# A change to a kernel

A Trainium2 kernel in raw Bass. Each change is traced through the code before it is run; then its result is given, and at the end why.

## The inputs

From the reference program:

~~~python
kernel_name = 'mk_xattn_ffn_d1_seqx_r4_7d5f06'
~~~

The reference program's inputs, by name, type and shape:

~~~text
x: float32 [32, 256, 256]
ctx_1024: float32 [32, 256, 256]
mask_BxS2_bf0: bool [32, 256]
L0_xattn_Wq: float32 [256, 1024]
L0_xattn_Wk: float32 [256, 1024]
L0_xattn_Wv: float32 [256, 1024]
L0_xattn_Wo: float32 [1024, 256]
L0_xattn_bo: float32 [256]
L0_ffn_router_w: float32 [32, 256]
L0_ffn_router_b: float32 [32]
L0_ffn_weights1: float32 [32, 256, 64]
L0_ffn_bias1: float32 [32, 64]
L0_ffn_weights2: float32 [32, 64, 256]
L0_ffn_bias2: float32 [32, 256]
~~~

## The kernel

This version passes the check below. Parts that the changes do not touch are left out, as marked.

~~~python
import numpy as np
import concourse.bass as bass
import concourse.mybir as mybir
F32 = mybir.dt.float32
F32R = mybir.dt.float32r
BF16 = mybir.dt.bfloat16
I32 = mybir.dt.int32
U32 = mybir.dt.uint32
U8 = mybir.dt.uint8
ALU = mybir.AluOpType
ACT = mybir.ActivationFunctionType
AX = mybir.AxisListType
B, N, D, H, DH = 32, 256, 256, 16, 64
INNER = H * DH
E, FH_ = 32, 64
PAIRS = H // 2
STEPS = B * PAIRS
TOK = B * N
PAGE = 128
PAGES = (TOK - (E - 1) + PAGE - 1) // PAGE + (E - 1)
ROW = 260
C_MEAN, C_RSTD, C_ID, C_EXP = 256, 257, 258, 259
GRP = 5
NRT, NFW, NFX, NFO = 24, 3, 4, 8
NFH = 3
NGRP = PAGES // GRP
PRE0 = -(-(E + 1) // GRP)
ROUND = 1.5 * 2.0 ** 23 * PAGE
WARM = 15
PG = 15
FLT_MAX = float(np.finfo(np.float32).max)
EPS = 1e-5
ITEMS = [("v", 1, 0), ("xT", 0, 1), ("v", 2, 0), ("v", 3, 0), None, ("v", 0, 1), ("x2T", 0, -1), None]
AHEAD = 3
SPLIT_ROWS = B - 2
K_LG = 15
SLOTS = 4
NXR = 3
FIRST, LAST = -13, STEPS + 20
def later(b):
    return 5 if b < SPLIT_ROWS - 1 else 2 if b < SPLIT_ROWS else 0
def items_of(i):
    row, k = i // PAIRS, i % PAIRS
    out = []
    if 0 <= i + AHEAD < STEPS:
        out.append(("qk", (i + AHEAD) // PAIRS, (i + AHEAD) % PAIRS))
    if i == -1:
        out.append(("v", 0, 0))
    elif ITEMS[k] and i != -3:
        kind, idx, ahead = ITEMS[k]
        out.append((kind, row + ahead, idx))
    out += [("lg", b, 0) for b in range(B) if i == PAIRS * b + K_LG + later(b)]
    return [it for it in out if 0 <= it[1] < B]
def attention_ffn_kernel(nc, x, ctx, mask, wq, wk, wv, wo, bo, rwt, rb, w1, w2, b1, out):
# ... lines 55 to 60 left out
    with ExitStack() as c:
        def sb(name, shape, dt=F32):
            return c.enter_context(nc.sbuf_tensor(name, shape, dt))
        def sem(name):
            return c.enter_context(nc.semaphore(name))
        pages = nc.dram_tensor("pages", [PAGES * PAGE, ROW], F32, kind="Internal").ap()
        pages_g = pages.rearrange("(g p) c -> p g c", p=128)
        with nc.sbuf_tensor("wqkv", [128, 6, 2, INNER], F32R) as WW:
            W = {n: [WW[:, 2 * k + part, :, :] for part in range(2)] for k, n in enumerate("qkv")}
        EW = sb("ew", [128, E, 2 * FH_ + D])
        WO = (sb("woh", [128, PAIRS, D], F32R), sb("wol", [128, PAIRS, D], F32R))
        RWT = sb("rwt", [128, 2, E])
        RB = sb("rb", [128, 2, E])
        BO = sb("bo", [128, 2, D])
# ... lines 75 to 82 left out
        X = sb("x", [128, 2, 2, D])
        CT = sb("ct", [128, 2, 2, N])
        XBO = sb("xbo", [128, 2, 2, D])
        XH = sb("xh", [128, 2, D])
        XT = (sb("xth", [128, 2, 2, N], F32R), sb("xtl", [128, 2, 2, N], F32R))
        CTT = (sb("ctth", [128, 2, 2, N], F32R), sb("cttl", [128, 2, 2, N], F32R))
        QK = sb("qk", [128, SLOTS, 4, N], F32R)
        HD = sb("hd", [128, SLOTS, 2, 128 + 2 * N], F32R)
        KD = sb("kd", [128, SLOTS, 2, N], F32R)
        V = sb("v", [128, 2, 2, INNER])
        PBT = sb("pbt", [128, 2, 2, 2, 386])
        PB, PT = PBT[:, 0, :, :, :], PBT[:, 1, :, :, :]
        OT = (sb("oth", [128, 2, N], F32R), sb("otl", [128, 2, N], F32R))
        MK = sb("mk", [128, 2, N], U8)
        MF = sb("mf", [128, N])
        MN = sb("mn", [128, N])
        M = sb("m", [128, 2, 384])
        DG = sb("dg", [128, 2, 128])
        dgr = sb("dgr", [128, 1])
        dg4 = sb("dg4", [128, 2, 2, 2])
        st1, mv1, ve1, rs1 = sb("st1", [128, 2, 6]), sb("mv1", [128, 2, 2]), sb("ve1", [128, 2]), sb("rs1", [128, 2])
        st2, ve2 = sb("st2", [128, 2, 6]), sb("ve2", [128, 2])
        nm, sm, rc = (sb(n, [128, 2, 4]) for n in ("nm", "sm", "rc"))
        sd = sb("sd", [128, 2, 4])
        XR = sb("xr", [128, NXR, 2, ROW])
        XX = sb("xx", [128, 2, 2, D])
        XH2, X2T = XX[:, 0, :, :], XX[:, 1, :, :]
        LG = sb("lg", [128, 2, E])
        LS = sb("ls", [128, 2, E])
        X2P = sb("x2p", [128, 3, 2, N], BF16)
        RWP = sb("rwp", [128, 2, 3, E], BF16)
# ... lines 114 to 117 left out
        OH = sb("oh", [128, 2, E], BF16)
        RK = sb("rk", [128, 2, E])
# ... lines 120 to 131 left out
        xr_flat = XR[:, :, :, :].rearrange("p a t c -> p (a t c)")
        xx_flat = XX[:, :, :, :].rearrange("p a t d -> p (a t d)")
        def parts(a, n, count, at=0):
            return [a[:, at + j * n:at + (j + 1) * n] for j in range(count)]
        RT = parts(v_flat, ROW, 15) + parts(pbt_flat, ROW, NRT - 15)
        FX = parts(xx_flat, D, 4)
        FXT, FHT = parts(x_flat, D, 2), parts(x_flat, 128, NFH, 2 * D)
        FW = parts(ct_flat, 3 * FH_, NFW)
        B1 = xbo_flat[:, 0:E]
        FO = [MF[:, :], MN[:, :], DG[:, :, :].rearrange("p j n -> p (j n)")] + parts(M[:, :, :].rearrange("p j n -> p (j n)"), D, 3) + parts(XH[:, :, :].rearrange("p t d -> p (t d)"), D, 2)
        PIECES = [("q", 0, 128), ("k", 0, 128), ("q", 128, 512), ("k", 128, 512), ("v", 0, 512), ("q", 512, 1024), ("k", 512, 1024),
                  ("v", 512, 1024), ("o", 0, 4), ("o", 4, 8)]
        STG = [v_flat[:, 0:256], v_flat[:, 256:512], v_flat[:, 512:1280], v_flat[:, 1280:2048], pbt_flat[:, 0:1024], xr_flat[:, 0:1024],
               xx_flat[:, :], pbt_flat[:, 1544:2568], v_flat[:, 2048:3072], v_flat[:, 3072:4096]]
        def piece(k, part):
            n, c0, c1 = PIECES[k]
            if n == "o":
                return STG[k].rearrange("p (c n) -> p c n", n=D), WO[part][:, c0:c1, :]
            return STG[k].rearrange("p (c n) -> p c n", c=2), W[n][part][:, :, c0:c1]
        PS = c.enter_context(nc.psum_tensor("ps", [128, 8, 512], F32))
        B_S, B_PT, B_O, B_WO, B_IT = 0, 2, 4, 5, 6
        B_H, B_Y = 2, 4
        SCORES = ((B_S + 1, 0, 1, 1), (B_S, 0, 0, 0), (B_S, 128, 1, 0), (B_S, N, 0, 1))
        RKP = PS[:, B_O, 320:320 + 3 * E]
        l_w = [sem(f"l_w{k}") for k in range(len(PIECES))]
        l_qk = [sem(f"l_qk{j}") for j in range(SLOTS)]
        l_c = [sem(f"l_c{j}") for j in range(5)]
        l_x, l_ct, l_mk = ([sem(f"{n}{j}") for j in range(2)] for n in ("l_x", "l_ct", "l_mk"))
        l_pre = [sem(f"l_pre{k}") for k in range(NGRP - PRE0 + 1)]
        w_lo = [sem(f"w_lo{k}") for k in range(len(PIECES))]
        p_s, p_it, p_pt, p_pv, p_wo, p_rk = (sem(n) for n in ("p_s", "p_it", "p_pt", "p_pv", "p_wo", "p_rk"))
        a_w, a_ex, a_pt, a_oh, a_xt, a_ct, a_qk, a_v, a_x2t = (
            sem(n) for n in ("a_w", "a_ex", "a_pt", "a_oh", "a_xt", "a_ct", "a_qk", "a_v", "a_x2t"))
        (v_c, v_mx, v_rc, v_pn, v_ol, v_xt, v_st, v_xh, v_dg, v_x2, v_s2, v_xh2, v_lg, v_oh, v_cn, v_pg, v_ad, v_t, v_ql, v_fx, v_m8, v_mi, v_ex, v_ls) = (
            sem(n) for n in ("v_c", "v_mx", "v_rc", "v_pn", "v_ol", "v_xt", "v_st", "v_xh", "v_dg", "v_x2", "v_s2", "v_xh2",
                             "v_lg", "v_oh", "v_cn", "v_pg", "v_ad", "v_t", "v_ql", "v_fx", "v_m8", "v_mi", "v_ex", "v_ls"))
        g_c, g_rs, g_xb, g_m, g_r2, g_id, g_t, g_kd, g_ct, g_rw, g_p = (
            sem(n) for n in ("g_c", "g_rs", "g_xb", "g_m", "g_r2", "g_id", "g_t", "g_kd", "g_ct", "g_rw", "g_p"))
        g_sc = [[sem(f"g_sc{j}{t}") for t in range(2)] for j in range(NXR)]
        f_rt = [sem(f"f_rt{j}") for j in range(NRT)]
        f_w = [sem(f"f_w{j}") for j in range(3)]
        f_o = [sem(f"f_o{j}") for j in range(NFO)]
        fv_x, fp_t, fa_t, fa_w, fp_h, fa_h, fp_y, fv_o, fv_1 = (
            sem(n) for n in ("fv_x", "fp_t", "fa_t", "fa_w", "fp_h", "fa_h", "fp_y", "fv_o", "fv_1"))
        def flat(a):
            return a.rearrange("p c n -> p (c n)")
        def bank_of(it):
            return B_IT + seq[it] % 2
        def step_of(b, k):
            return PAIRS * b + k + (later(b) if k >= K_LG else 0)
        def row_at(i, k):
            for b in range(B):
                if step_of(b, k) == i:
                    return b
        def first_row_of(g):
            return max(0, -(-(GRP * g - E) // 2))
        def fill_step(g):
            return 2 * g + 4 if g < PRE0 else PAIRS * first_row_of(g) + 8
        SPLITS = {-8: (0, 1), -7: (2,), -6: (3,), -2: (4,), -1: (5, 6), 0: (7,), 2: (8,), 4: (9,)}
        DVE_SPLITS = 5
        K_ST1, K_RS1, K_XH = -11, -9, -8
        K_LOAD, K_CT, K_M, K_DG, K_XB = -16, -8, -6, -1, -3
        K_X2, K_RS2, K_XH2, K_RK, K_PG, K_ADDR = 11, 11, 13, 18, 19, 22
        K_SPLIT = (14, 15, 16, 17, 17)
        block = c.enter_context(nc.Block())
        @block.sync
        def _(sp):
            def load_x(b):
                if b >= 2:
                    sp.wait_ge(v_xh, 2 * (b - 1))
                    sp.wait_ge(g_xb, b - 1)
                sp.dma_start(X[:, b % 2, :, :], x_v[b]).then_inc(l_x[b % 2], 16)
            def load_context(b):
                if b >= 2:
                    sp.wait_ge(g_ct, b - 1)
                sp.dma_start(CT[:, b % 2, :, :], c_v[b]).then_inc(l_ct[b % 2], 16)
            def load_mask(b):
                if b >= 2:
                    sp.wait_ge(g_m, 4 * (b - 1))
                sp.dma_start(MK[:, b % 2, :], mask[b].partition_broadcast(128)).then_inc(l_mk[b % 2], 16)
# ... lines 212 to 225 left out
            def weights(k):
                n, c0, c1 = PIECES[k]
                src = {"q": wq, "k": wk, "v": wv, "o": wo}[n].rearrange("(c p) n -> p c n", p=128)
                sp.dma_start(piece(k, 0)[0], src[:, c0:c1, :] if n == "o" else src[:, :, c0:c1]).then_inc(l_w[k], 16)
# ... lines 230 to 284 left out
        def _(pe):
# ... lines 286 to 305 left out
            def transpose_x(it):
                b, bank = it[1], PS[:, bank_of(it), :]
                bank_free(it)
                pe.wait_ge(v_xh, 2 * (b + 1))
                for ch in range(2):
                    for t in range(2):
                        ins = pe.transpose(bank[:, ch * 256 + t * 128:ch * 256 + t * 128 + 128],
                                           XH[:, t, ch * 128:ch * 128 + 128], ident[:, :])
                ins.then_inc(p_it, 1)
# ... lines 315 to 337 left out
            def values_of_context(it):
                _, b, idx = it
                j, t, half, bank = b % 2, idx % 2, idx // 2, PS[:, bank_of(it), :]
                bank_free(it)
                if b == 0 and idx in (0, 2):
                    pe.wait_ge(w_lo[4 if idx == 0 else 7], 1)
                for ch in range(2):
                    (ch_hi, ch_lo), cols = [a[:, j, ch, t * 128:t * 128 + 128] for a in CTT], slice(half * 512, half * 512 + 512)
                    pe.matmul(bank, ch_hi, W["v"][0][:, ch, cols], start=ch == 0, stop=False)
                    pe.matmul(bank, ch_hi, W["v"][1][:, ch, cols], start=False, stop=False)
                    ins = pe.matmul(bank, ch_lo, W["v"][0][:, ch, cols], start=False, stop=ch == 1)
                ins.then_inc(p_it, 1)
            def transpose_x2(it):
                b, bank = it[1], PS[:, bank_of(it), :]
                bank_free(it)
                pe.wait_ge(v_xh2, 2 * (b + 1))
                for ch in range(2):
                    for t in range(2):
                        ins = pe.transpose(bank[:, ch * 256 + t * 128:ch * 256 + t * 128 + 128],
                                           XH2[:, t, ch * 128:ch * 128 + 128], ident[:, :])
                ins.then_inc(p_it, 1)
# ... lines 359 to 381 left out
            def item(it):
                if it[0] == "qk":
                    queries_keys(it)
                elif it[0] == "v":
                    values_of_context(it)
                elif it[0] == "xT":
                    transpose_x(it)
                elif it[0] == "x2T":
                    transpose_x2(it)
                else:
                    route(it)
            def scores(i):
                j = i % SLOTS
                def second(h, dst):
                    pe.matmul(dst, HD[:, j, h, 0:128], HD[:, j, h, 128:128 + N], start=True, stop=False)
                    return pe.matmul(dst, HD[:, j, h, 0:128], HD[:, j, h, 128 + N:], start=False, stop=True)
                pe.wait_ge(l_qk[j], 128 * (i // SLOTS + 1))
                if i >= 1:
                    pe.wait_ge(v_mx, 4 * i)
                second(1, PS[:, B_S + 1, 0:N]).then_inc(p_s, 1)
                for n, (q, k) in enumerate(((0, 0), (0, 1), (3, 0))):
                    pe.matmul(PS[:, B_S, 0:N], QK[:, j, q, 0:128], KD[:, j, k, :], start=n == 0, stop=n == 2)
                second(0, PS[:, B_S, N:2 * N]).then_inc(p_s, 1)
            def transposes(i):
                pe.wait_ge(v_pn, 2 * i + 2)
                for h in range(2):
                    if i >= 1:
                        pe.wait_ge(a_pt, 2 * (i - 1) + h + 1)
                    for k in range(3):
                        ins = pe.transpose(PS[:, B_PT + h, k * 128 + k // 2:k * 128 + k // 2 + 128],
                                           PB[:, i % 2, h, k * 128:k * 128 + 128], ident[:, :])
                    ins.then_inc(p_pt, 1)
            def ranks_of(b):
                done = min(step_of(b, K_RK) - 2, STEPS)
                pe.wait_ge(v_oh, 2 * (b + 1))
                pe.wait_ge(a_oh, done)
                pe.wait_ge(v_ol, done)
                pe.matmul(RKP[:, 0:E], tri[:, :], OH[:, 0, :], start=True, stop=True)
                pe.matmul(RKP[:, E:2 * E], tri[:, :], OH[:, 1, :], start=True, stop=False)
                pe.matmul(RKP[:, E:2 * E], ones[:, :], OH[:, 0, :], start=False, stop=True)
                pe.matmul(RKP[:, 2 * E:3 * E], ones[:, :], OH[:, 0, :], start=True, stop=False)
                pe.matmul(RKP[:, 2 * E:3 * E], ones[:, :], OH[:, 1, :], start=False, stop=True).then_inc(p_rk, 1)
            def values(i):
                b, p = divmod(i, PAIRS)
                j = b % 2
                if i >= 1:
                    pe.wait_ge(a_oh, i)
                    pe.wait_ge(v_ol, i)
                ranked = row_at(i + 1, K_RK)
                if ranked is not None:
                    pe.wait_ge(v_cn, 2 * (ranked + 1))
                pe.wait_ge(a_pt, 2 * i + 2)
                if i == 0:
                    pe.wait_ge(v_c, 6)
                if p in (0, 4):
                    pe.wait_ge(a_v, 4 * b + (2 if p == 0 else 4))
                for k in range(2):
                    for h in range(2):
                        col = (2 * p + h) * 64
                        ins = pe.matmul(PS[64 * h:64 * h + 64, B_O, 128 * k:N + 1], V[:, j, k, col:col + 64],
                                        PT[:, i % 2, h, 257 * k:257 + 129 * k], start=k == 0, stop=k == 1)
                ins.then_inc(p_pv, 1)
            def project(i):
                b, p = divmod(i, PAIRS)
                if b == 0 and p in (0, 4):
                    pe.wait_ge(w_lo[8 + p // 4], 1)
                if i == STEPS - 1:
                    pe.wait_ge(a_oh, i + 1)
                    pe.wait_ge(v_ol, i + 1)
                if p == 0 and b >= 1:
                    pe.wait_ge(v_x2, b)
                for t in range(2):
                    (oh, ol), (wh, wl) = [a[:, i % 2, t * 128:t * 128 + 128] for a in OT], [w[:, p, :] for w in WO]
                    dst = PS[:, B_WO, t * D:t * D + D]
                    pe.matmul(dst, oh, wh, start=p == 0 and t == 0, stop=False, skip_group_check=True)
                    pe.matmul(dst, oh, wl, start=False, stop=False, skip_group_check=True)
                    ins = pe.matmul(dst, ol, wh, start=False, stop=p == PAIRS - 1, skip_group_check=True)
                ins.then_inc(p_wo, 1)
            def keep_warm(n):
                for _ in range(n):
                    pe.matmul(PS[:, B_S, :], XT[0][:, 0, 0, 0:128], XT[0][:, 0, :, :], start=True, stop=True)
            for i in range(FIRST, LAST):
                its = items_of(i)
                if i == STEPS + 3:
                    pe.wait_ge(v_mx, 4 * STEPS)
                    keep_warm(15)
                if i in (0, 1):
# ... lines 469 to 487 left out
            def f_expert(j):
                pe.wait_ge(f_rt[j % NRT], 16 * (j // NRT + 1))
                experts[j] = pe.value_load(RT[j % NRT][0:1, C_EXP:C_EXP + 1].bitcast(I32), min_val=0, max_val=E - 1)
            def f_transposes(j):
                pe.wait_ge(fv_x, j + 1)
                for ch in range(2):
                    ins = pe.transpose(PS[:, j % 2, ch * 128:ch * 128 + 128], FX[j % NFX][:, ch * 128:ch * 128 + 128], ident[:, :])
                ins.then_inc(fp_t, 1)
            def f_hidden(j):
                pe.wait_ge(fa_t, j + 1)
                pe.wait_ge(fa_w, j + 1)
                for ch in range(2):
                    ins = pe.matmul(PS[:, B_H + j % 2, 0:128], FW[j % NFW][:, ch * FH_:ch * FH_ + 2 * FH_],
                                    FXT[j % 2][:, ch * 128:ch * 128 + 128], start=ch == 0, stop=ch == 1)
                ins.then_inc(fp_h, 1)
            def f_out(j):
                if j == 0:
                    pe.wait_ge(f_w[1], 16)
                pe.wait_ge(fa_h, j + 1)
                if j >= 2:
                    pe.wait_ge(fv_o, j - 1)
                pe.matmul(PS[:, B_Y + j % 2, 0:D], FHT[j % NFH][0:FH_ + 1, :],
                          EW[0:FH_ + 1, bass.ds(experts[j], 1), 2 * FH_:].rearrange("p e n -> p (e n)"), start=True, stop=True).then_inc(fp_y, 1)
# ... lines 511 to 522 left out
        def _(act):
            def split(k):
                act.wait_ge(l_w[k], 16)
                src, hi = piece(k, 0)
                act.copy(hi, src).then_inc(a_w, 1)
            def evacuate(it):
                kind, b, idx = it
                j, bank = b % 2, PS[:, bank_of(it), :]
                if kind == "xT":
                    act.wait_ge(p_it, seq[it] + 1)
                    act.copy(flat(XT[0][:, j, :, :]), bank).then_inc(a_xt, 1)
                elif kind == "qk":
                    i = PAIRS * b + idx
                    act.wait_ge(p_it, seq[it] + 1)
                    if i >= SLOTS:
                        act.wait_ge(p_s, 2 * (i - SLOTS + 1))
                    act.copy(QK[:, i % SLOTS, 0:2, :].rearrange("p s n -> p (s n)"), bank).then_inc(a_qk, 1)
                elif kind == "v":
                    t, half = idx % 2, idx // 2
# ... lines 542 to 545 left out
                    elif b == 1 and idx == 0:
                        act.wait_ge(w_lo[8], 1)
                        act.wait_ge(w_lo[9], 1)
                    act.copy(V[:, j, t, half * 512:half * 512 + 512], bank).then_inc(a_v, 1)
                elif kind == "x2T":
                    act.wait_ge(p_it, seq[it] + 1)
                    if 1 <= b <= SPLIT_ROWS:
                        act.wait_ge(g_p, 5 * b)
                    act.copy(flat(X2T[:, :, :]), bank).then_inc(a_x2t, 1)
            def context_high(b):
                act.wait_ge(l_ct[b % 2], 16 * (b // 2 + 1))
                if b >= 2:
                    act.wait_ge(p_it, max(seq[("qk", b - 2, PAIRS - 1)], seq[("v", b - 2, 3)]) + 1)
                act.copy(flat(CTT[0][:, b % 2, :, :]), flat(CT[:, b % 2, :, :])).then_inc(a_ct, 1)
            def out_high(k):
                act.wait_ge(v_fx, k + 1)
                if k >= 2:
                    act.wait_ge(p_wo, k - 1)
                act.copy(OT[0][:, k % 2, :], PS[:, B_O, 0:N]).then_inc(a_oh, 1)
            def exponentials(i):
                if i >= 2:
                    act.wait_ge(v_rc, 2 * (i - 1))
                for n, (_bank, _at, h, qb) in enumerate(SCORES):
                    q, buf = 2 * h + qb, PB[:, i % 2, h, qb * 128:128 + 256 * qb]
                    act.wait_ge(v_mx, 4 * i + n + 1)
                    act.activation(buf, buf, ACT.Exp, bias=nm[:, i % 2, q:q + 1], scale=-1.0,
                                   accum_out=sm[:, i % 2, q:q + 1]).then_inc(a_ex, 1)
            def transposed(k):
                if k == 0:
                    act.wait_ge(w_lo[7], 1)
                for h in range(2):
                    act.wait_ge(p_pt, 2 * k + h + 1)
                    if h == 0 and k >= 2:
                        act.wait_ge(p_pv, k - 1)
                    act.copy(PT[:, k % 2, h, 0:385], PS[:, B_PT + h, 0:385]).then_inc(a_pt, 1)
            for i in range(FIRST, LAST):
                its = items_of(i)
# ... lines 583 to 600 left out
            def f_expert(j):
                act.wait_ge(f_rt[j % NRT], 16 * (j // NRT + 1))
                experts[j] = act.value_load(RT[j % NRT][0:1, C_EXP:C_EXP + 1].bitcast(I32), min_val=0, max_val=E - 1)
            def f_w1(j):
                if j == 0:
                    act.wait_ge(f_w[0], 16)
                if j >= NFW:
                    act.wait_ge(fp_h, j - NFW + 1)
                act.copy(FW[j % NFW][:, 0:2 * FH_], EW[:, bass.ds(experts[j], 1), 0:2 * FH_].rearrange("p e n -> p (e n)")).then_inc(fa_w, 1)
            def f_relu(j):
                if j == 0:
                    act.wait_ge(f_w[2], 16)
                act.wait_ge(fp_h, j + 1)
                if j >= NFH:
                    act.wait_ge(fp_y, j - NFH + 1)
                act.activation(FHT[j % NFH][0:FH_, :], PS[0:FH_, B_H + j % 2, 0:128], ACT.Relu, scale=1.0,
                               bias=B1[0:FH_, bass.ds(experts[j], 1)]).then_inc(fa_h, 1)
            def f_xt(j):
                act.wait_ge(fp_t, j + 1)
                if j >= 2:
                    act.wait_ge(fp_h, j - 1)
                act.copy(FXT[j % 2], PS[:, j % 2, 0:D]).then_inc(fa_t, 1)
# ... lines 623 to 636 left out
        def _(dve):
            dve.memset(ones[:, :], 1.0).then_inc(v_c, 1)
            dve.memset(cnt[:, :, :], 0.0).then_inc(v_c, 1)
            dve.memset(incl[:, :, :], 0.0).then_inc(v_c, 1)
            dve.memset(PS[:, B_PT:B_PT + 2, 256:257], 0.0).then_inc(v_c, 1)
            dve.memset(dg4[:, :, :, 1:2], 0.0).then_inc(v_c, 1)
            def split_low(k):
                dve.wait_ge(a_w, k + 1)
                src, hi = piece(k, 0)
                dve.tensor_tensor(piece(k, 1)[1], src, hi.bitcast(F32), ALU.subtract).then_inc(w_lo[k], 1)
            def qk_low(it):
                i = PAIRS * it[1] + it[2]
                dve.wait_ge(a_qk, i + 1)
                dve.tensor_tensor(QK[:, i % SLOTS, 3:1:-1, :], PS[:, bank_of(it), :].rearrange("p (s n) -> p s n", s=2),
                                  QK[:, i % SLOTS, 0:2, :].bitcast(F32), ALU.subtract).then_inc(v_ql, 1)
            def x_low(it):
                b = it[1]
                hi, lo = [flat(t[:, b % 2, :, :]) for t in XT]
                dve.wait_ge(a_xt, b + 1)
                dve.tensor_tensor(lo, PS[:, bank_of(it), :], hi.bitcast(F32), ALU.subtract).then_inc(v_xt, 1)
            def stats1(b, t):
                if t == 0:
                    dve.wait_ge(l_x[b % 2], 16 * (b // 2 + 1))
                    if b >= 1:
                        dve.wait_ge(v_xh, 2 * b)
                dve.bn_stats(st1[:, t, :], X[:, b % 2, t, :]).then_inc(v_st, 1)
            def moments1(b):
                for t in range(2):
                    dve.wait_ge(v_st, 4 * b + t + 1)
                    dve.bn_aggr(mv1[:, t, :], st1[:, t, :]).then_inc(v_st, 1)
            def norm1(b):
                dve.wait_ge(g_rs, 2 * (b + 1))
                dve.wait_ge(v_st, 4 * (b + 1))
                if b >= 1:
                    dve.wait_ge(p_it, seq[("xT", b - 1, 0)] + 1)
                for t in range(2):
                    dve.tensor_scalar(XH[:, t, :], X[:, b % 2, t, :], mv1[:, t, 0:1], rs1[:, t:t + 1],
                                      ALU.subtract, ALU.mult).then_inc(v_xh, 1)
            def degenerate(b):
                j = b % 2
                dve.wait_ge(g_m, 4 * (b + 1))
                if b >= 2:
                    dve.wait_ge(v_fx, PAIRS * (b - 1))
                dve.tensor_tensor_scan(DG[:, j, :], MF[:, 0:128], MF[:, 0:128], 1.0, ALU.mult, ALU.min).then_inc(v_dg, 1)
                dve.tensor_reduce(dgr[:, :], M[:, j, 0:128], AX.X, ALU.max).then_inc(v_dg, 1)
                dve.wait_ge(v_dg, 3 * b + 2)
                dve.tensor_scalar(dg4[:, j, :, 0], dgr[:, 0:1].to_broadcast([128, 2]),
                                  -FLT_MAX, float(N - 128), ALU.is_equal, ALU.mult).then_inc(v_dg, 1)
            def masked(i):
                b = i // PAIRS
                if i == 0:
                    dve.wait_ge(w_lo[4], 1)
                if i >= 2:
                    dve.wait_ge(p_pt, 2 * (i - 1))
                for n, (bank, at, h, qb) in enumerate(SCORES):
                    q, s, width = 2 * h + qb, slice(qb * 128, 128 + 256 * qb), 128 + 128 * qb
                    if n < 2:
                        dve.wait_ge(p_s, 2 * i + n + 1)
                    dve.tensor_tensor_reduce(out=PB[:, i % 2, h, s], in0=PS[:, bank, at:at + width], in1=M[:, b % 2, s], scale=-0.125,
                                             scalar=FLT_MAX, op0=ALU.add, op1=ALU.min, accum_out=nm[:, i % 2, q:q + 1]).then_inc(v_mx, 1)
            def normalise(i):
                b, j = i // PAIRS, i % 2
                dve.wait_ge(a_ex, 4 * i + 4)
                if i % PAIRS == 0:
                    dve.wait_ge(v_dg, 3 * (b + 1))
                dve.tensor_tensor(sd[:, j, :], sm[:, j, :], dg4[:, b % 2, :, :].rearrange("p h q -> p (h q)"), ALU.add).then_inc(v_rc, 1)
                dve.wait_ge(v_rc, 2 * i + 1)
                if i >= 2:
                    dve.wait_ge(v_pn, 2 * (i - 1))
                dve.reciprocal(rc[:, j, :], sd[:, j, :]).then_inc(v_rc, 1)
                dve.wait_ge(v_rc, 2 * i + 2)
                recs = rc[:, j, :].rearrange("p (h q) -> p h q", q=2)
                for qb in range(2):
                    buf = PB[:, j, :, qb * 128:128 + 256 * qb]
                    dve.tensor_tensor(buf, buf, recs[:, :, qb:qb + 1].to_broadcast([128, 2, 128 + 128 * qb]), ALU.mult).then_inc(v_pn, 1)
            def mean_rows(k):
                dve.wait_ge(p_pv, k + 1)
                dve.scalar_tensor_tensor(PS[:, B_O, 0:128], DG[:, k // PAIRS % 2, :], PS[:, B_O, N:N + 1], PS[:, B_O, 0:128],
                                         ALU.mult, ALU.add).then_inc(v_fx, 1)
            def o_low(k):
                dve.wait_ge(a_oh, k + 1)
                dve.tensor_tensor(OT[1][:, k % 2, :], PS[:, B_O, 0:N], OT[0][:, k % 2, :].bitcast(F32), ALU.subtract).then_inc(v_ol, 1)
            def residual(b):
                j = b % NXR
                dve.wait_ge(p_wo, PAIRS * (b + 1))
                dve.wait_ge(g_xb, b + 1)
                if b >= NXR:
                    dve.wait_ge(g_sc[j][0], 16 * (b // NXR))
                    dve.wait_ge(g_sc[j][1], 16 * (b // NXR))
                if b == 0:
                    dve.wait_ge(w_lo[5], 1)
                dve.tensor_tensor(XR[:, j, :, 0:D], PS[:, B_WO, :].rearrange("p (t d) -> p t d", t=2), XBO[:, b % 2, :, :],
                                  ALU.add).then_inc(v_x2, 1)
            def stats2(b):
                dve.wait_ge(v_x2, b + 1)
                for t in range(2):
                    dve.bn_stats(st2[:, t, :], XR[:, b % NXR, t, 0:D]).then_inc(v_s2, 1)
            def moments2(b):
                for t in range(2):
                    dve.wait_ge(v_s2, 4 * b + t + 1)
                    dve.bn_aggr(XR[:, b % NXR, t, C_MEAN:C_RSTD + 1], st2[:, t, :]).then_inc(v_s2, 1)
            def norm2(b):
                j = b % NXR
                dve.wait_ge(g_r2, 2 * (b + 1))
                dve.wait_ge(v_s2, 4 * (b + 1))
                if b == 0:
                    dve.wait_ge(w_lo[6], 1)
                else:
                    dve.wait_ge(p_it, seq[("x2T", b - 1, 0)] + 1)
                for t in range(2):
                    dve.tensor_scalar(XH2[:, t, :], XR[:, j, t, 0:D], XR[:, j, t, C_MEAN:C_MEAN + 1], XR[:, j, t, C_RSTD:C_RSTD + 1],
                                      ALU.subtract, ALU.mult).then_inc(v_xh2, 1)
            def logits(b):
                it = ("lg", b, 0)
# ... lines 751 to 754 left out
                if b < SPLIT_ROWS:
                    dve.tensor_reduce(LS[:, :, :], PS[:, bank_of(it), 0:6 * E].rearrange("p (t c e) -> p t e c", t=2, c=3), AX.X,
                                      ALU.add).then_inc(v_ls, 1)
                    dve.wait_ge(v_ls, b + 1)
                    dve.tensor_tensor(LG[:, :, :], LS[:, :, :], RB[:, :, :], ALU.add).then_inc(v_lg, 1)
                else:
                    dve.tensor_tensor(LG[:, :, :], PS[:, bank_of(it), 0:2 * E].rearrange("p (t e) -> p t e", t=2), RB[:, :, :],
                                      ALU.add).then_inc(v_lg, 1)
            def greatest(b):
                dve.wait_ge(v_lg, b + 1)
                for t in range(2):
                    dve.max(mx8[:, t, :], LG[:, t, :]).then_inc(v_m8, 1)
            def expert(b):
                dve.wait_ge(v_m8, 2 * (b + 1))
                for t in range(2):
                    dve.max_index(ix8[:, t, :], mx8[:, t, :], LG[:, t, :]).then_inc(v_mi, 1)
            def expert_out(b):
                dve.wait_ge(v_mi, 2 * (b + 1))
                if b >= 1:
                    dve.wait_ge(v_oh, 2 * b)
                dve.tensor_copy(ixf[:, :], ix8[:, :, 0]).then_inc(v_ex, 1)
                dve.tensor_copy(XR[:, b % NXR, :, C_EXP].bitcast(I32), ix8[:, :, 0]).then_inc(v_ex, 1)
            def one_hot(b):
                dve.wait_ge(v_ex, 2 * (b + 1))
                if b >= 1:
                    dve.wait_ge(v_ad, b)
                    dve.wait_ge(p_rk, b)
                for t in range(2):
                    dve.tensor_scalar(OH[:, t, :], iota[:, :], ixf[:, t:t + 1], None, ALU.is_equal).then_inc(v_oh, 1)
            def ranks(b):
                dve.wait_ge(p_rk, b + 1)
                dve.wait_ge(p_pv, min(step_of(b, K_RK) - 1, STEPS))
                if b >= 1:
                    dve.wait_ge(v_pg, PG * b)
                old, new = cnt[:, b % 2, :], cnt[:, (b + 1) % 2, :]
                dve.tensor_tensor(RK[:, :, :], RKP[:, 0:2 * E].rearrange("p (t e) -> p t e", t=2),
                                  old.unsqueeze(1).to_broadcast([128, 2, E]), ALU.add).then_inc(v_cn, 1)
                dve.tensor_tensor(new, RKP[:, 2 * E:3 * E], old, ALU.add).then_inc(v_cn, 1)
            def two(a):
                return a[:, :].unsqueeze(1).to_broadcast([128, 2, E])
            def new_rows(b):
                dve.wait_ge(v_cn, 2 * b + 2)
                dve.scalar_tensor_tensor(pg_d[:, :], cnt[:, (b + 1) % 2, :], (PAGE - 1) / 2, lim[:, :], ALU.add, ALU.subtract).then_inc(v_pg, 1)
                dve.tensor_tensor(pg_g[:, :, :], RK[:, :, :], two(lim), ALU.is_ge).then_inc(v_pg, 1)
                dve.tensor_tensor(pg_a0[:, :, :], RK[:, :, :], two(off), ALU.add).then_inc(v_pg, 1)
            def new_pages(b):
                dve.wait_ge(v_pg, PG * b + 1)
                dve.tensor_scalar(need_t[:, :], pg_d[:, :], ROUND, ROUND, ALU.add, ALU.subtract).then_inc(v_pg, 1)
            def hand_out(b):
                dve.wait_ge(v_pg, PG * b + 4)
                dve.tensor_tensor_scan(incl[:, b % 2, :], onesf[:, :], need_t[:, :], incl[:, (b + 1) % 2, E - 1:E], ALU.mult, ALU.add).then_inc(v_pg, 1)
                dve.tensor_tensor(pg_nl[:, :], need_t[:, :], lo[:, :], ALU.add).then_inc(v_pg, 1)
            def shift(b):
                dve.wait_ge(v_pg, PG * b + 6)
                dve.tensor_tensor(pg_D[:, :], incl[:, b % 2, :], pg_nl[:, :], ALU.subtract).then_inc(v_pg, 1)
            def moved(b):
                dve.wait_ge(v_pg, PG * b + 7)
                dve.tensor_tensor(pg_gd[:, :, :], pg_g[:, :, :], two(pg_D), ALU.mult).then_inc(v_pg, 1)
            def place(b):
                dve.wait_ge(v_pg, PG * b + 8)
                dve.tensor_tensor(pg_a[:, :, :], pg_a0[:, :, :], pg_gd[:, :, :], ALU.add).then_inc(v_pg, 1)
            def select(b):
                dve.wait_ge(v_pg, PG * b + 9)
                for t in range(2):
                    dve.tensor_tensor_reduce(out=pg_s[:, t, :], in0=OH[:, t, :], in1=pg_a[:, t, :], scale=1.0, scalar=0.0,
                                             op0=ALU.mult, op1=ALU.add, accum_out=adr[:, t:t + 1]).then_inc(v_pg, 1)
            def addresses(b):
                dve.wait_ge(v_pg, PG * b + 11)
                if b >= 2:
                    dve.wait_ge(g_sc[(b - 2) % NXR][0], 16 * ((b - 2) // NXR + 1))
                    dve.wait_ge(g_sc[(b - 2) % NXR][1], 16 * ((b - 2) // NXR + 1))
                dve.tensor_copy(adri[:, b % 2, :], adr[:, :]).then_inc(v_ad, 1)
                dve.scalar_tensor_tensor(pg_nD[:, :], need_t[:, :], 0.0, pg_D[:, :], ALU.is_gt, ALU.mult).then_inc(v_pg, 1)
                dve.tensor_tensor(lim[:, :], lim[:, :], need_t[:, :], ALU.add).then_inc(v_pg, 1)
            def update(b):
                dve.wait_ge(v_pg, PG * b + 12)
                dve.tensor_tensor(off[:, :], off[:, :], pg_nD[:, :], ALU.add).then_inc(v_pg, 1)
                dve.tensor_tensor(lo[:, :], pg_nl[:, :], pg_nD[:, :], ALU.add).then_inc(v_pg, 1)
            dve.wait_ge(g_c, 13)
            dve.wait_ge(v_c, 5)
            for i in range(FIRST, LAST):
                its = items_of(i)
                for k in SPLITS.get(i, ()):
                    if k < DVE_SPLITS:
                        split_low(k)
                if i == 0:
                    qk_low(its[0])
                    its = []
                if i == 1:
                    dve.wait_ge(w_lo[7], 1)
                    dve.memset(PT[:, :, :, 385:386], 1.0 / N).then_inc(v_c, 1)
                if (b := row_at(i, K_PG)) is not None:
                    ranks(b)
                if 0 <= i - 3 < STEPS:
                    mean_rows(i - 3)
                if 0 <= i < STEPS:
                    masked(i)
                if 0 <= i - 3 < STEPS:
                    o_low(i - 3)
                if (b := row_at(i, K_ST1 + 2)) is not None:
                    moments1(b)
                if (b := row_at(i, K_XH)) is not None:
                    norm1(b)
                if (b := row_at(i, K_DG)) is not None:
                    degenerate(b)
                if (b := row_at(i, K_X2)) is not None:
                    residual(b)
                    stats2(b)
# ... lines 863 to 904 left out
            def f_norm(j):
                dve.wait_ge(f_rt[j % NRT], 16 * (j // NRT + 1))
                if j >= NFX:
                    dve.wait_ge(fp_t, j - NFX + 1)
                r = RT[j % NRT]
                dve.tensor_scalar(FX[j % NFX], r[:, 0:D], r[:, C_MEAN:C_MEAN + 1], r[:, C_RSTD:C_RSTD + 1],
                                  ALU.subtract, ALU.mult).then_inc(fv_x, 1)
            def f_final(j):
                dve.wait_ge(fp_y, j + 1)
                if j >= NFO:
                    dve.wait_ge(f_o[j % NFO], 16 * (j // NFO))
                dve.scalar_tensor_tensor(FO[j % NFO], PS[:, B_Y + j % 2, 0:D], 0.0, RT[j % NRT][:, 0:D],
                                         ALU.max, ALU.add).then_inc(fv_o, 1)
# ... lines 918 to 928 left out
        def _(gp):
# ... lines 930 to 947 left out
            def split_low(k):
                gp.wait_ge(a_w, k + 1)
                src, hi = piece(k, 0)
                gp.tensor_tensor(piece(k, 1)[1], src, hi.bitcast(F32), ALU.subtract).then_inc(w_lo[k], 1)
            def rstd1(b):
                gp.wait_ge(v_st, 4 * (b + 1))
                if b >= 1:
                    gp.wait_ge(v_xh, 2 * b)
                gp.tensor_scalar(ve1[:, :], mv1[:, :, 1], EPS, None, ALU.add).then_inc(g_t, 1)
                gp.wait_ge(g_t, b + 1)
                gp.tensor_tensor(rs1[:, :], ve1[:, :], mhalf[:, :], ALU.pow).then_inc(g_rs, 2)
                gp.wait_ge(g_rs, 2 * (b + 1))
            def context_low(b):
                hi, lo = [flat(t[:, b % 2, :, :]) for t in CTT]
                gp.wait_ge(a_ct, b + 1)
                gp.tensor_tensor(lo, flat(CT[:, b % 2, :, :]), hi.bitcast(F32), ALU.subtract).then_inc(g_ct, 1)
            def split_router():
                gp.wait_ge(l_c[2], 16)
                gp.tensor_copy(RWP[:, :, 0, :], RWT[:, :, :]).then_inc(g_rw, 1)
                gp.wait_ge(g_rw, 1)
                gp.tensor_tensor(rw_rest[:, :, :], RWT[:, :, :], RWP[:, :, 0, :], ALU.subtract).then_inc(g_rw, 1)
                gp.wait_ge(g_rw, 2)
                gp.tensor_copy(RWP[:, :, 1, :], rw_rest[:, :, :]).then_inc(g_rw, 1)
                gp.wait_ge(g_rw, 3)
                gp.tensor_tensor(rw_rest[:, :, :], rw_rest[:, :, :], RWP[:, :, 1, :], ALU.subtract).then_inc(g_rw, 1)
                gp.wait_ge(g_rw, 4)
                gp.tensor_copy(RWP[:, :, 2, :], rw_rest[:, :, :]).then_inc(g_rw, 1)
                gp.wait_ge(g_rw, 5)
            def split_x2(b, n):
                if n == 0:
                    gp.wait_ge(a_x2t, b + 1)
                    if b >= 1:
                        gp.wait_ge(p_it, seq[("lg", b - 1, 0)] + 1)
                else:
                    gp.wait_ge(g_p, 5 * b + n)
                x2, part = flat(X2T[:, :, :]), flat(X2P[:, n // 2, :, :])
                if n % 2:
                    gp.tensor_tensor(x2, x2, part, ALU.subtract).then_inc(g_p, 1)
                else:
                    gp.tensor_copy(part, x2).then_inc(g_p, 1)
            def x_bias(b):
                if b == 0:
                    gp.wait_ge(l_c[0], 16)
                    gp.wait_ge(l_c[1], 16)
                gp.wait_ge(l_x[b % 2], 16 * (b // 2 + 1))
                if b >= 2:
                    gp.wait_ge(v_x2, b - 1)
                gp.tensor_tensor(XBO[:, b % 2, :, :], X[:, b % 2, :, :], BO[:, :, :], ALU.add).then_inc(g_xb, 1)
            def mask_tile(b):
                j = b % 2
                gp.wait_ge(l_mk[j], 16 * (b // 2 + 1))
                if b >= 1:
                    gp.wait_ge(v_dg, 3 * b)
                if b >= 2:
                    gp.wait_ge(v_mx, 4 * PAIRS * (b - 1))
                gp.tensor_copy(MF[:, :], MK[:, j, :]).then_inc(g_m, 1)
                gp.wait_ge(g_m, 4 * b + 1)
                gp.tensor_scalar(MN[:, :], MF[:, :], -FLT_MAX, None, ALU.mult).then_inc(g_m, 1)
                gp.wait_ge(g_m, 4 * b + 2)
                gp.affine_select(M[:, j, 0:128], MN[:, 0:128], [[-1, 128]], ALU.is_ge, -FLT_MAX, base=0,
                                 channel_multiplier=1).then_inc(g_m, 1)
                gp.affine_select(M[:, j, 128:384], MN[:, :], [[-1, 256]], ALU.is_ge, -FLT_MAX, base=128,
                                 channel_multiplier=1).then_inc(g_m, 1)
                gp.wait_ge(g_m, 4 * b + 4)
            def rstd2(b):
                j = b % NXR
                gp.wait_ge(v_s2, 4 * (b + 1))
                gp.tensor_scalar(ve2[:, :], XR[:, j, :, C_RSTD], EPS, None, ALU.add).then_inc(g_r2, 1)
                gp.wait_ge(g_r2, 2 * b + 1)
                gp.tensor_tensor(XR[:, j, :, C_RSTD], ve2[:, :], mhalf[:, :], ALU.pow).then_inc(g_r2, 1)
                gp.iota(XR[:, j, :, C_ID].bitcast(I32), [[128, 2]], base=N * b, channel_multiplier=1).then_inc(g_id, 1)
            def dispatch(b):
                gp.wait_ge(v_ad, b + 1)
                gp.wait_ge(g_id, b + 1)
                if b == 0:
                    gp.wait_ge(l_pre[0], 16 * PRE0)
                for g in range(PRE0, NGRP):
                    if first_row_of(g) == b:
                        gp.wait_ge(l_pre[g - PRE0 + 1], 16)
                for t in range(2):
                    gp.indirect_dma_start(pages[:, :], bass.IndirectOffsetOnAxis(adri[:, b % 2, t:t + 1], 0), XR[:, b % NXR, t, :], None,
                                          bounds_check=PAGES * PAGE - 1, oob_is_err=False).then_inc(g_sc[b % NXR][t], 16)
            for i in range(FIRST, LAST):
                if i == PAIRS:
                    split_router()
                if i == K_M:
                    gp.memset(KD[:, :, :, :].bitcast(F32), 0.0).then_inc(g_kd, 1)
                for k in SPLITS.get(i, ()):
                    if k >= DVE_SPLITS:
                        split_low(k)
                if (b := row_at(i, K_RS1)) is not None:
                    rstd1(b)
                if (b := row_at(i, K_CT)) is not None:
# ... lines 1041 to 1057 left out
_OUTS = [((B, N, D), "float32")]
def kernel(x, ctx_1024, mask_BxS2_bf0, L0_xattn_Wq, L0_xattn_Wk, L0_xattn_Wv, L0_xattn_Wo, L0_xattn_bo, L0_ffn_router_w,
# ... lines 1060 to 1071 left out
    for name, a in given.items():
        a = _np.ascontiguousarray(a)
        arrays[f"in_{name}_dram"] = a
        args.append(nc.dram_tensor(f"in_{name}_dram", a.shape, _mybir.dt.from_np(a.dtype), kind="ExternalInput").ap())
    for i, (shape, dtype) in enumerate(_OUTS):
        args.append(nc.dram_tensor(f"out_{i}_dram", shape, _mybir.dt.from_np(_np.dtype(dtype)), kind="ExternalOutput").ap())
# ... lines 1078 to 1081 left out
~~~

## The check

Each version is built for the chip and then run in the instruction-level simulator with its race detector on. The run must end, and the outputs must be finite and agree with the reference within bounds. A version can fail by a data race, a semaphore race, a deadlock, NaN or inf, wrong values, a read of memory that it has not written, or a refusal by the build. The simulator fills memory that was never written with NaN and refuses most reads of bytes that still belong to an earlier tile.

## Change 1, to the kernel above

~~~diff
--- before.py
+++ after.py
@@ -92,10 +92,11 @@
         V = sb("v", [128, 2, 2, INNER])
         PBT = sb("pbt", [128, 2, 2, 2, 386])
         PB, PT = PBT[:, 0, :, :, :], PBT[:, 1, :, :, :]
+        OR = sb("or", [128, 2, N + 1])
+        mean = sb("mean", [128, 128])
         OT = (sb("oth", [128, 2, N], F32R), sb("otl", [128, 2, N], F32R))
         MK = sb("mk", [128, 2, N], U8)
         MF = sb("mf", [128, N])
-        MN = sb("mn", [128, N])
         M = sb("m", [128, 2, 384])
         DG = sb("dg", [128, 2, 128])
         dgr = sb("dgr", [128, 1])
@@ -138,7 +139,7 @@
         FXT, FHT = parts(x_flat, D, 2), parts(x_flat, 128, NFH, 2 * D)
         FW = parts(ct_flat, 3 * FH_, NFW)
         B1 = xbo_flat[:, 0:E]
-        FO = [MF[:, :], MN[:, :], DG[:, :, :].rearrange("p j n -> p (j n)")] + parts(M[:, :, :].rearrange("p j n -> p (j n)"), D, 3) + parts(XH[:, :, :].rearrange("p t d -> p (t d)"), D, 2)
+        FO = [MF[:, :], OR[:, 0, 0:D], DG[:, :, :].rearrange("p j n -> p (j n)")] + parts(M[:, :, :].rearrange("p j n -> p (j n)"), D, 3) + parts(XH[:, :, :].rearrange("p t d -> p (t d)"), D, 2)
         PIECES = [("q", 0, 128), ("k", 0, 128), ("q", 128, 512), ("k", 128, 512), ("v", 0, 512), ("q", 512, 1024), ("k", 512, 1024),
                   ("v", 512, 1024), ("o", 0, 4), ("o", 4, 8)]
         STG = [v_flat[:, 0:256], v_flat[:, 256:512], v_flat[:, 512:1280], v_flat[:, 1280:2048], pbt_flat[:, 0:1024], xr_flat[:, 0:1024],
@@ -162,11 +163,11 @@
         p_s, p_it, p_pt, p_pv, p_wo, p_rk = (sem(n) for n in ("p_s", "p_it", "p_pt", "p_pv", "p_wo", "p_rk"))
         a_w, a_ex, a_pt, a_oh, a_xt, a_ct, a_qk, a_v, a_x2t = (
             sem(n) for n in ("a_w", "a_ex", "a_pt", "a_oh", "a_xt", "a_ct", "a_qk", "a_v", "a_x2t"))
-        (v_c, v_mx, v_rc, v_pn, v_ol, v_xt, v_st, v_xh, v_dg, v_x2, v_s2, v_xh2, v_lg, v_oh, v_cn, v_pg, v_ad, v_t, v_ql, v_fx, v_m8, v_mi, v_ex, v_ls) = (
-            sem(n) for n in ("v_c", "v_mx", "v_rc", "v_pn", "v_ol", "v_xt", "v_st", "v_xh", "v_dg", "v_x2", "v_s2", "v_xh2",
-                             "v_lg", "v_oh", "v_cn", "v_pg", "v_ad", "v_t", "v_ql", "v_fx", "v_m8", "v_mi", "v_ex", "v_ls"))
-        g_c, g_rs, g_xb, g_m, g_r2, g_id, g_t, g_kd, g_ct, g_rw, g_p = (
-            sem(n) for n in ("g_c", "g_rs", "g_xb", "g_m", "g_r2", "g_id", "g_t", "g_kd", "g_ct", "g_rw", "g_p"))
+        (v_c, v_mx, v_rc, v_pn, v_xt, v_st, v_xh, v_dg, v_x2, v_s2, v_xh2, v_lg, v_oh, v_cn, v_pg, v_ad, v_t, v_ql, v_m8, v_mi, v_ex, v_ls) = (
+            sem(n) for n in ("v_c", "v_mx", "v_rc", "v_pn", "v_xt", "v_st", "v_xh", "v_dg", "v_x2", "v_s2", "v_xh2",
+                             "v_lg", "v_oh", "v_cn", "v_pg", "v_ad", "v_t", "v_ql", "v_m8", "v_mi", "v_ex", "v_ls"))
+        g_c, g_rs, g_xb, g_m, g_r2, g_id, g_t, g_kd, g_ct, g_rw, g_p, g_fx, g_oh, g_ol = (
+            sem(n) for n in ("g_c", "g_rs", "g_xb", "g_m", "g_r2", "g_id", "g_t", "g_kd", "g_ct", "g_rw", "g_p", "g_fx", "g_oh", "g_ol"))
         g_sc = [[sem(f"g_sc{j}{t}") for t in range(2)] for j in range(NXR)]
         f_rt = [sem(f"f_rt{j}") for j in range(NRT)]
         f_w = [sem(f"f_w{j}") for j in range(3)]
@@ -415,7 +416,6 @@
                 done = min(step_of(b, K_RK) - 2, STEPS)
                 pe.wait_ge(v_oh, 2 * (b + 1))
                 pe.wait_ge(a_oh, done)
-                pe.wait_ge(v_ol, done)
                 pe.matmul(RKP[:, 0:E], tri[:, :], OH[:, 0, :], start=True, stop=True)
                 pe.matmul(RKP[:, E:2 * E], tri[:, :], OH[:, 1, :], start=True, stop=False)
                 pe.matmul(RKP[:, E:2 * E], ones[:, :], OH[:, 0, :], start=False, stop=True)
@@ -426,7 +426,6 @@
                 j = b % 2
                 if i >= 1:
                     pe.wait_ge(a_oh, i)
-                    pe.wait_ge(v_ol, i)
                 ranked = row_at(i + 1, K_RK)
                 if ranked is not None:
                     pe.wait_ge(v_cn, 2 * (ranked + 1))
@@ -445,9 +444,8 @@
                 b, p = divmod(i, PAIRS)
                 if b == 0 and p in (0, 4):
                     pe.wait_ge(w_lo[8 + p // 4], 1)
-                if i == STEPS - 1:
-                    pe.wait_ge(a_oh, i + 1)
-                    pe.wait_ge(v_ol, i + 1)
+                pe.wait_ge(g_oh, i + 1)
+                pe.wait_ge(g_ol, i + 1)
                 if p == 0 and b >= 1:
                     pe.wait_ge(v_x2, b)
                 for t in range(2):
@@ -558,10 +556,10 @@
                     act.wait_ge(p_it, max(seq[("qk", b - 2, PAIRS - 1)], seq[("v", b - 2, 3)]) + 1)
                 act.copy(flat(CTT[0][:, b % 2, :, :]), flat(CT[:, b % 2, :, :])).then_inc(a_ct, 1)
             def out_high(k):
-                act.wait_ge(v_fx, k + 1)
+                act.wait_ge(p_pv, k + 1)
                 if k >= 2:
-                    act.wait_ge(p_wo, k - 1)
-                act.copy(OT[0][:, k % 2, :], PS[:, B_O, 0:N]).then_inc(a_oh, 1)
+                    act.wait_ge(g_ol, k - 1)
+                act.copy(OR[:, k % 2, :], PS[:, B_O, 0:N + 1]).then_inc(a_oh, 1)
             def exponentials(i):
                 if i >= 2:
                     act.wait_ge(v_rc, 2 * (i - 1))
@@ -676,7 +674,7 @@
                 j = b % 2
                 dve.wait_ge(g_m, 4 * (b + 1))
                 if b >= 2:
-                    dve.wait_ge(v_fx, PAIRS * (b - 1))
+                    dve.wait_ge(g_fx, 2 * PAIRS * (b - 1))
                 dve.tensor_tensor_scan(DG[:, j, :], MF[:, 0:128], MF[:, 0:128], 1.0, ALU.mult, ALU.min).then_inc(v_dg, 1)
                 dve.tensor_reduce(dgr[:, :], M[:, j, 0:128], AX.X, ALU.max).then_inc(v_dg, 1)
                 dve.wait_ge(v_dg, 3 * b + 2)
@@ -709,13 +707,6 @@
                 for qb in range(2):
                     buf = PB[:, j, :, qb * 128:128 + 256 * qb]
                     dve.tensor_tensor(buf, buf, recs[:, :, qb:qb + 1].to_broadcast([128, 2, 128 + 128 * qb]), ALU.mult).then_inc(v_pn, 1)
-            def mean_rows(k):
-                dve.wait_ge(p_pv, k + 1)
-                dve.scalar_tensor_tensor(PS[:, B_O, 0:128], DG[:, k // PAIRS % 2, :], PS[:, B_O, N:N + 1], PS[:, B_O, 0:128],
-                                         ALU.mult, ALU.add).then_inc(v_fx, 1)
-            def o_low(k):
-                dve.wait_ge(a_oh, k + 1)
-                dve.tensor_tensor(OT[1][:, k % 2, :], PS[:, B_O, 0:N], OT[0][:, k % 2, :].bitcast(F32), ALU.subtract).then_inc(v_ol, 1)
             def residual(b):
                 j = b % NXR
                 dve.wait_ge(p_wo, PAIRS * (b + 1))
@@ -845,12 +836,8 @@
                     dve.memset(PT[:, :, :, 385:386], 1.0 / N).then_inc(v_c, 1)
                 if (b := row_at(i, K_PG)) is not None:
                     ranks(b)
-                if 0 <= i - 3 < STEPS:
-                    mean_rows(i - 3)
                 if 0 <= i < STEPS:
                     masked(i)
-                if 0 <= i - 3 < STEPS:
-                    o_low(i - 3)
                 if (b := row_at(i, K_ST1 + 2)) is not None:
                     moments1(b)
                 if (b := row_at(i, K_XH)) is not None:
@@ -1002,11 +989,12 @@
                     gp.wait_ge(v_mx, 4 * PAIRS * (b - 1))
                 gp.tensor_copy(MF[:, :], MK[:, j, :]).then_inc(g_m, 1)
                 gp.wait_ge(g_m, 4 * b + 1)
-                gp.tensor_scalar(MN[:, :], MF[:, :], -FLT_MAX, None, ALU.mult).then_inc(g_m, 1)
+                gp.tensor_scalar(M[:, j, 128:384], MF[:, :], -FLT_MAX, None, ALU.mult).then_inc(g_m, 1)
                 gp.wait_ge(g_m, 4 * b + 2)
-                gp.affine_select(M[:, j, 0:128], MN[:, 0:128], [[-1, 128]], ALU.is_ge, -FLT_MAX, base=0,
+                gp.affine_select(M[:, j, 0:128], M[:, j, 128:256], [[-1, 128]], ALU.is_ge, -FLT_MAX, base=0,
                                  channel_multiplier=1).then_inc(g_m, 1)
-                gp.affine_select(M[:, j, 128:384], MN[:, :], [[-1, 256]], ALU.is_ge, -FLT_MAX, base=128,
+                gp.wait_ge(g_m, 4 * b + 3)
+                gp.affine_select(M[:, j, 128:384], M[:, j, 128:384], [[-1, 256]], ALU.is_ge, -FLT_MAX, base=128,
                                  channel_multiplier=1).then_inc(g_m, 1)
                 gp.wait_ge(g_m, 4 * b + 4)
             def rstd2(b):
@@ -1027,7 +1015,21 @@
                 for t in range(2):
                     gp.indirect_dma_start(pages[:, :], bass.IndirectOffsetOnAxis(adri[:, b % 2, t:t + 1], 0), XR[:, b % NXR, t, :], None,
                                           bounds_check=PAGES * PAGE - 1, oob_is_err=False).then_inc(g_sc[b % NXR][t], 16)
+            def out_split(k):
+                raw, j = OR[:, k % 2, :], k // PAIRS % 2
+                gp.wait_ge(a_oh, k + 1)
+                gp.tensor_scalar(mean[:, :], DG[:, j, :], raw[:, N:N + 1], None, ALU.mult).then_inc(g_fx, 1)
+                gp.wait_ge(g_fx, 2 * k + 1)
+                gp.tensor_tensor(raw[:, 0:128], raw[:, 0:128], mean[:, :], ALU.add).then_inc(g_fx, 1)
+                gp.wait_ge(g_fx, 2 * k + 2)
+                if k >= 2:
+                    gp.wait_ge(p_wo, k - 1)
+                gp.tensor_copy(OT[0][:, k % 2, :], raw[:, 0:N]).then_inc(g_oh, 1)
+                gp.wait_ge(g_oh, k + 1)
+                gp.tensor_tensor(OT[1][:, k % 2, :], raw[:, 0:N], OT[0][:, k % 2, :].bitcast(F32), ALU.subtract).then_inc(g_ol, 1)
             for i in range(FIRST, LAST):
+                if 0 <= i - 3 < STEPS:
+                    out_split(i - 3)
                 if i == PAIRS:
                     split_router()
                 if i == K_M:
~~~

### Trace

1. Hunks in order.
- Adds `OR` [128, 2, 257] and `mean` [128, 128] in SBUF; removes `MN`.
- `FO[1]` moves from `MN` to `OR[:, 0, 0:D]`.
- Drops `v_ol`, `v_fx`; adds `g_fx`, `g_oh`, `g_ol`.
- `ranks_of`, `values`: the `v_ol` waits go.
- `project(i)`: waits `g_oh`, `g_ol` >= i+1 on every step.
- `out_high(k)`: waits `p_pv` k+1 and `g_ol` k-1, copies `PS[:, B_O, 0:N + 1]` to `OR`.
- `degenerate`: waits `g_fx` >= 16(b-1).
- `mean_rows`, `o_low` and their calls leave the vector engine.
- `mask_tile` works in `M[:, j, 128:384]` in place, with one more `g_m` wait.
- New `out_split(k)` on GpSimd at step k+3, first in its loop.

2. Space. `OR` adds 2056 bytes a partition, `mean` 512, `MN` frees 1024: net 1544 bytes. Some allocations are left out, so the total cannot be formed.

3. Operands. Does GpSimd touch PSUM? `out_split` reads `DG`, `OR`, `mean`, `OT[0]`, all SBUF; the scalar `raw[:, N:N + 1]` is a [128, 1] fp32 column. The ScalarE copy reads 257 columns of one bank, all written by `values` (k=0 covers `0:N + 1`). The F32R output of `gp.tensor_tensor` has the form of `context_low`. `gp.tensor_copy` into F32R is new; the Trainium skill does not say how it rounds. Since `OT[1]` is `raw` minus the stored high part, hi+lo still gives `raw`; without rounding lo would be zero and precision would rest on how the matmul reads hi. A small risk stays here.

4. Bank `B_O`. Writer `values(i)` waits `a_oh` >= i, so copy i-1 is done. `out_high(k)` waits `p_pv` >= k+1. The only other users are `ranks_of` and `ranks`. For b=0: K_RK step is 18+5 = 23, `done` = 21, so copies 0..20 have finished. `ranks(0)` at step 24 waits `p_pv` >= 22, so `values(21)` is done, but can `out_high(21)` read the bank while `ranks(0)` reads `RKP`? In `values`, `row_at(i + 1, K_RK)` hits i=22, which waits `v_cn` >= 2, so `values(22)` follows `ranks(0)`. Previously `out_high(21)` waited `v_fx` >= 22, and `mean_rows(21)` is issued at step 24 after `ranks(0)` on the vector queue. That wait is gone.

5. What now orders `ranks(b)` against `out_high(21)`? `ranks(0)` needs `p_rk` >= 1 and `p_pv` >= 22. `out_high(21)` needs `p_pv` >= 22 and `g_ol` >= 20. `ranks_of(0)` waits only for `a_oh` >= 21, which is copy 20. `g_ol` >= 20 comes from `out_split(19)`, issued at GpSimd step 22; its waits on vector semaphores up to that step cannot include `v_cn` of step 24. `out_high` on ScalarE is placed by lines left out; by the old chain it sits at step 24, after `mean_rows(21)` could run. Its ScalarE neighbours wait on `v_mx` and `v_rc`. If `exponentials(24)` precedes it, `v_mx` >= 97 comes from `masked(24)`, issued after `ranks(0)`, which would order it by vector queue position only. If `out_high(21)` comes first in step 24, the latest vector wait is `v_mx` >= 96 from `masked(23)`, before `ranks(0)`. Which holds? In the old vector order `o_low(21)` follows `masked(24)` and needs `a_oh` >= 22; both placements fit. `scores(24)` on PE and `project(21)` depend on neither choice. The printed lines leave the pair unordered.

6. Is this pair a fault? Both sides only read: ScalarE columns 0..256, VectorE columns 320..415 of bank 4, all 128 partitions. The Trainium skill, "PSUM — Partial Sum Buffer", states that any two different engines on the same bank and quadrant at once collide, reads against reads included, disjoint columns included. Both instructions are released by the same event, `p_pv` reaching 22: `ranks` was written to wait for exactly the `values` whose result `out_high(21)` now copies straight away. This recurs for every row: b=1 gives step 31, `p_pv` >= 30, copy 29. For b=31, step 266, the bound is clipped to 256: `done` = 256, all copies finish before `ranks_of`, no clash there.

7. `OR` slots. `out_high(k)` overwrites slot k%2 after `g_ol` >= k-1, the last read of `out_split(k-2)`, which itself follows the earlier three ops by waits. `out_split(k)` waits `a_oh` >= k+1. k=0,1 need no wait; k=255 waits 254. Sound.

8. `mean`. The write in trip k follows the read in trip k-1, and `gp.wait_ge(g_fx, 2 * k + 2)` of that trip confirmed completion. Counts: 2 per trip.

9. `DG`. Write by `degenerate(b)`, read by `out_split(8b..8b+7)`. Order: `normalise(8b)` waits `v_dg` >= 3(b+1), then `v_pn`, `p_pt`, `a_pt`, `p_pv`, `a_oh`, each a wait in the chain. Reuse: `g_fx` >= 16(b-1) covers k up to 8(b-1)-1; for b=2, step 15 needs k=7, issued at GpSimd step 10. No cycle.

10. `OT`. `out_split(k)` waits `p_wo` >= k-1 before the hi write; the lo write follows `g_oh` >= k+1. `project(i)` waits both. Cycle test: GpSimd step k+3 needs `a_oh` k+1, from `values(k)`; later GpSimd work (`rstd2`, `split_x2`, `mask_tile`) is now behind it. `residual(0)` at step 11 needs `p_wo` >= 8, needing `out_split(7)` at step 10, which is earlier. `rstd2(0)` at step 11 follows `out_split(8)`, which needs `out_high(8)` and `values(8)`, not `g_r2`. The PE loop order is partly left out; the printed waits give no cycle.

11. Removed waits on the vector queue: `p_pv` k+1 and `a_oh` k+1 each step. `normalise` and `masked` carry their own waits. `masked(i)` reads `M` with no `g_m` wait, but follows `degenerate(b)` at step 8b-1, which waits `g_m` >= 4(b+1). `sm` reuse is guarded by `v_rc`. The lost order that matters is the one in step 5.

12. `mask_tile`. Four `g_m` increments as before. The third op reads `M[:, j, 128:256]` after wait 4b+2; the in-place fourth op waits 4b+3. The earlier write of `M` is still behind `v_mx` >= 32(b-1) and `v_dg` >= 3b. Values equal the old `MN` path.

13. `FO[1]` in `OR` slot 0: the last attention read is `out_split(254)`, before `project(254)`, `residual(31)` and, on the vector queue, `f_final(1)`. Ordered.

14. Weighing. SBUF reuse, counts and values close. The open item is bank `B_O`: dropping `v_fx` from `out_high` leaves a ScalarE read and the VectorE reads of `ranks` unordered in the printed lines, first at step 24. An unseen ScalarE placement could hide it, and lesser risks are space and the F32R copy. The forecast is a PSUM bank conflict reported as a data race.

Verdict before the run: it fails with a data race (chance of passing: 27 in 100).

### Result

The version failed with a data race.

~~~text
PsumBankConflict: PSUM bank conflict (core 0): DVE READ(ps) and the earlier Activation READ(ps) both use PSUM bank 4, partitions 0-31, and nothing orders them: the earlier instruction is Activation instruction #225 and engine DVE is only synchronized with Activation instructions through #223.
Prior Instruction I-20368 : ACT TensorCopy wait:S[g_ol]>=20 out=[dt.float32@or_set+257:[[514, 128], [1, 257]]] in=[dt.float32@ps_set+2048:[[4096, 128], [1, 257]]]  update:S[a_oh]++1
Current Instruction I-28697 : DVE TensorTensor wait:S[p_pv]>=22 out=[dt.float32@rk_set:[[64, 128], [1, 64]]] in=[dt.float32@ps_set+2368:[[4096, 128], [1, 64]], dt.float32@cnt_set:[[64, 128], [0, 2], [1, 32]]] op=AluOpType.add  update:S[v_cn]++1
~~~

## Trying a fix

Steps 4 to 6 found this: Activation #225, waiting `g_ol` >= 20, is `out_high(21)`; the DVE add, waiting `p_pv` >= 22, is in `ranks(0)`. Both read bank 4. The copy at k = `step_of(b, K_RK)` - 2 needs `v_cn` >= 2(b+1), as `values(k + 1)` already has.

~~~diff
--- before.py
+++ after.py
@@ -560,4 +560,7 @@
                 if k >= 2:
                     act.wait_ge(g_ol, k - 1)
+                ranked = row_at(k + 2, K_RK)
+                if ranked is not None:
+                    act.wait_ge(v_cn, 2 * (ranked + 1))
                 act.copy(OR[:, k % 2, :], PS[:, B_O, 0:N + 1]).then_inc(a_oh, 1)
             def exponentials(i):
~~~

Copies up to k-1 precede `ranks` through `a_oh` and `p_rk`; copy k now follows both its reads, and later copies follow `values(k + 1)`. Rows 30 and 31 need no wait, since all 256 copies precede their `ranks_of`. A new cycle is unlikely: the old `v_fx` wait already put this copy after `ranks`. The F32R copy on GpSimd, its rounding and orders in left-out lines stay as risks that the first fault may have hidden. Chance of passing: 77 in 100.

The patched version passed the check.

The run confirms that `v_cn` in `out_high` orders the pair and adds no deadlock in the simulator; the patched version was not run on a chip. It is a cure: both reads of `ranks(b)` finish before copy k starts. It gives up the freedom for that copy to come first. Another place is `ranks`, with a wait on `a_oh` for the copy. Where the copy stands among the left-out ScalarE lines could not be read before the run, so the absence of a cycle there rests on the run.

## Why change 1 failed

The rule comes from the Trainium skill, "PSUM — Partial Sum Buffer": two different engines that access one bank and quadrant at the same time collide, read against read and disjoint columns included. Before the change `out_high` waited `v_fx` from `mean_rows`, which the vector queue issued after `ranks`. By that page a chip would be harmed when the reads overlap: status 1004 and mostly wrong data for the readers.

The trace in hindsight. Steps 4 to 6 decided it. Two statements are false, though neither bears on the forecast. Step 4 calls `ranks_of` and `ranks` the only other users of bank 4, but `B_Y` is 4 as well, so `f_out` writes that bank and `f_final` reads it in the expert phase. Step 6 says the clash recurs for every row and excepts only b=31, but for b=30 the K_RK step is 258 and `done` is already 256, so that row has no clash either. Step 5 leaned on the left-out ScalarE loop; the message settles it, since nothing ordered the pair. Steps 2, 3 and 10 left space, the F32R copy and the PE order open. The patched version keeps `OR`, `mean` and `out_split` unchanged and passed, so these hold in the simulator; how a chip rounds in that copy was not tested. No second fault showed.

To carry over. When work on a PSUM bank moves off an engine and a wait is replaced, list every other engine that touches that bank in the same quadrants, readers of other columns included, and find the chain of waits that now orders each pair that could overlap.
